# A change to a kernel

A Trainium2 kernel in Tile for eight cores. Each change is traced through the code before it is run; then its result is given, and at the end why.

## The inputs

From the reference program:

~~~python
kernel_name = 'mk_macaron_d1_jaxref_r8_27e66d'
~~~

The reference program's inputs, by name, type and shape, before any split over the cores:

~~~text
L0_attn_x: bfloat16 [8, 256, 256]
L0_attn_w_q: bfloat16 [256, 256]
L0_attn_w_k: bfloat16 [256, 256]
L0_attn_w_v: bfloat16 [256, 256]
L0_attn_w_o: bfloat16 [256, 256]
L0_attn_gate: bfloat16 [1]
L0_attn_memories: bfloat16 [4, 256, 256]
L0_attn_memory_norms: bfloat16 [4, 256]
L0_ffn_w_gate: bfloat16 [256, 64]
L0_ffn_w_shared_up: bfloat16 [256, 128]
L0_ffn_w_shared_down: bfloat16 [64, 256]
L0_ffn_w_up: bfloat16 [64, 256, 64]
L0_ffn_w_down: bfloat16 [64, 32, 256]
~~~

## The kernel

This version passes the check below.

~~~python
import concourse.tile as tile
from concourse import bass, mybir
from concourse.replica_groups import get_cc_xor_peer_info
from contextlib import ExitStack
BF = mybir.dt.bfloat16
F32 = mybir.dt.float32
ACT = mybir.ActivationFunctionType
OP = mybir.AluOpType
AX = mybir.AxisListType
GROUPS = [list(range(8))]
def input_shard_spec():
    return {"L0_attn_x": (("core_a", "core_b", "hbm"), None, None)}
class K:
    def __init__(self, tc, ins, outs):
        self.turn = 0
        self.tc, self.nc, self.outs = tc, tc.nc, outs
        self.ins = {k: v[tuple(slice(None) for _ in v.shape)] for k, v in ins.items()}
    def ps(self, shape, dtype=F32, name="ps", b=None):
        if b is None:
            k, self.turn = self.turn, (self.turn + 1) % 8
        else:
            k = (self.base + b) % 8
        return self.psum.tile(shape, dtype, name=name, tag=f"b{k}")
    def mm(self, out, lhsT, rhs, start, stop=True):
        return self.nc.tensor.matmul(out, lhsT, rhs, start=start, stop=stop, skip_group_check=True)
    def loads(self):
        nc, ins = self.nc, self.ins
        W = self.wp
        self.x0 = W.tile([128, 2, 256], BF, name="x0")
        nc.sync.dma_start(out=self.x0[:], in_=ins["L0_attn_x"].flatten_outer_dims().rearrange("(t p) c -> p t c", p=128))
        self.wg = W.tile([128, 2, 64], BF, name="wg")
        nc.scalar.dma_start(out=self.wg[:], in_=ins["L0_ffn_w_gate"].rearrange("(p j) e -> p j e", j=2))
        self.wut, self.wu, self.wd = [], [], []
        up = ins["L0_ffn_w_up"].rearrange("(a e) (p j) h -> a p e (j h)", a=2, j=4)
        for q in range(8):
            if q % 2 == 0:
                t2 = W.tile([128, 8, 4, 64], BF, name=f"wu{q}")
                for a in range(2):
                    nc.sync.dma_start(out=t2[64 * a:64 * a + 64].rearrange("p e j h -> p e (j h)"), in_=up[a, :, 4 * q:4 * q + 8, :])
            self.wut.append(t2[:, 4 * (q % 2):4 * (q % 2) + 4])
            self.wu.append(W.tile([128, 4, 2, 4, 32], BF, name=f"wr{q}"))
        self.wsu = W.tile([128, 4, 128], BF, name="wsu")
        for a in range(2):
            nc.sync.dma_start(out=self.wsu[64 * a:64 * a + 64], in_=ins["L0_ffn_w_shared_up"].rearrange("(p j) e -> p j e", j=4))
        self.wsd = W.tile([128, 256], BF, name="wsd")
        nc.vector.memset(self.wsd[64:128, :], 0.0)
        nc.sync.dma_start(out=self.wsd[0:64, :], in_=ins["L0_ffn_w_shared_down"])
        down = ins["L0_ffn_w_down"].rearrange("(a q e) h c -> a (e h) q c", a=2, e=4)
        for q in range(2):
            t = W.tile([128, 2, 4, 256], BF, name=f"wd{q}")
            for a in range(2):
                nc.sync.dma_start(out=t[:, a], in_=down[a, :, 4 * q:4 * q + 4, :])
            self.wd.append(t)
        self.wn = {n: W.tile([128, 2, 256], BF, name="n" + n) for n in ("w_q", "w_k", "w_v", "w_o")}
        for n in ("w_q", "w_k", "w_v"):
            self.load_weight(n)
        self.gate = W.tile([128, 1], BF, name="gate")
        nc.sync.dma_start(out=self.gate[:], in_=ins["L0_attn_gate"].unsqueeze(0).to_broadcast([128, 1]))
        self.nrm = W.tile([4, 256], BF, name="nrm")
        nc.sync.dma_start(out=self.nrm[:], in_=ins["L0_attn_memory_norms"])
        self.mem = W.tile([128, 4, 2, 256], BF, name="mem")
    def load_weight(self, n):
        pat = "(p t) c -> p t c" if n == "w_o" else "(t p) c -> p t c"
        self.nc.sync.dma_start(out=self.wn[n][:], in_=self.ins["L0_attn_" + n].rearrange(pat, p=128))
    def load_attention(self):
        self.load_weight("w_o")
        self.nc.sync.dma_start(out=self.mem[:], in_=self.ins["L0_attn_memories"].rearrange("m (t p) e -> p m t e", p=128))
    def relay(self, q):
        eng = self.nc.gpsimd if q in (1, 3, 5, 6, 7) else self.nc.vector
        for v in range(2):
            eng.tensor_copy(out=self.wu[q][:, :, v], in_=self.wut[q][:, :, :, 32 * v:32 * v + 32].rearrange("p e j h -> p j e h"))
    def consts(self):
        nc, C = self.nc, self.cp
        g = nc.gpsimd
        U32 = mybir.dt.uint32
        self.junk = C.tile([128, 512], BF, name="junk")
        nc.vector.memset(self.junk[:].bitcast(U32), 0x3C003C00)
        self.pid = nc.vector.partition_id()
        self.eps = C.tile([128, 1], F32, name="eps")
        nc.vector.memset(self.eps[:], 1e-5)
        self.eps4 = C.tile([128, 1], F32, name="eps4")
        nc.vector.memset(self.eps4[:], 4e-5)
        self.neg1 = C.tile([128, 1], F32, name="neg1")
        nc.vector.memset(self.neg1[:], -1.0)
        one = C.tile([128, 128], F32, name="one")
        g.memset(one[:], 1.0)
        self.ones32 = one
        self.mean32 = C.tile([128, 128], F32, name="mean32")
        nc.vector.memset(self.mean32[:], 1.0 / 256)
        self.id32 = C.tile([128, 128], F32, name="id32")
        g.affine_select(out=self.id32[:], in_=one[:], pattern=[[-1, 128]], compare_op=OP.is_equal, fill=0.0, base=0, channel_multiplier=1)
        tri = C.tile([8, 8], BF, name="tri")
        g.affine_select(out=tri[:], in_=one[0:8, 0:8], pattern=[[1, 8]], compare_op=OP.is_gt, fill=0.0, base=0, channel_multiplier=-1)
        self.id = C.tile([128, 128], BF, name="idb")
        g.tensor_copy(out=self.id[:], in_=self.id32[:])
        self.id2 = C.tile([128, 128], BF, name="id2")
        nc.vector.tensor_scalar_mul(out=self.id2[:], in0=self.id32[:], scalar1=2.0)
        self.um = C.tile([128, 257], BF, name="um")
        g.memset(self.um[:, 128:257], 1.0)
        g.affine_select(out=self.um[:, 0:128], in_=one[:], pattern=[[1, 128]], compare_op=OP.is_gt, fill=0.0, base=0, channel_multiplier=-1)
        self.onesb = self.um[:, 256:257]
        self.tri = tri
        self.wm = C.tile([32, 2, 256], BF, name="wm")
        self.negb = C.tile([128, 128], BF, name="negb")
        nc.vector.memset(self.negb[:], -1.0)
        self.hs = C.tile([128, 256], BF, name="hs")
        nc.vector.memset(self.hs[64:128, :], 0.0)
    def consts2(self):
        nc, C = self.nc, self.cp
        g = nc.gpsimd
        U32 = mybir.dt.uint32
        one = self.ones32
        NEG = -1.0e9
        zero = C.tile([128, 128], BF, name="zero")
        g.memset(zero[:], 0.0)
        self.mqk = C.tile([128, 128], BF, name="mqk")
        self.mkq = C.tile([128, 128], BF, name="mkq")
        g.affine_select(out=self.mqk[:], in_=zero[:], pattern=[[-1, 128]], compare_op=OP.is_ge, fill=NEG, base=0, channel_multiplier=1)
        g.affine_select(out=self.mkq[:], in_=zero[:], pattern=[[1, 128]], compare_op=OP.is_ge, fill=NEG, base=0, channel_multiplier=-1)
        self.aug = C.tile([128, 1], F32, name="aug")
        a4 = C.tile([128, 4], F32, name="a4")
        g.affine_select(out=a4[:], in_=one[:, 0:4], pattern=[[-32, 4]], compare_op=OP.is_equal, fill=0.0, base=-16, channel_multiplier=1)
        self.a4 = a4
        self.wqp = C.tile([128, 2, 16, 32], BF, name="wqp")
        g.memset(self.wqp[:].bitcast(U32), 0)
        self.wkp = C.tile([128, 2, 16, 32], BF, name="wkp")
        g.memset(self.wkp[:].bitcast(U32), 0)
        self.negm = [C.tile([128, n, 4, 32], BF, name=f"negm{k}") for k, n in enumerate((4, 2, 2))]
        for t in self.negm:
            g.memset(t[:].bitcast(U32), 0)
        self.vaug = C.tile([128, 2, 16, 17], BF, name="vaug")
        g.memset(self.vaug[:, :, :, 16], 1.0)
    def bank(self, dtype=F32, name="b", b=None):
        return self.ps([128, 512 if dtype == F32 else 1024], dtype, name=name, b=b)[:]
    def busy(self, p, n):
        for k in range(n):
            self.mm(p, self.id[:], self.junk[:, 0:p.shape[-1]], start=True)
    def warm(self, n):
        p = self.bank(name="wu")
        for k in range(n):
            self.mm(p, self.junk[:, 0:128], self.junk[:], start=(k == 0))
    def attn_weights(self, names, b=None):
        nc, C = self.nc, self.cp
        ps = {}
        for n in names:
            src = self.wn[n]
            q = self.bank(BF, name="wT", b=b)
            p = q[:, 0:512].rearrange("p (j c) -> p j c", j=2)
            for j in range(2):
                for t in range(2):
                    blk = src[:, t, j::2] if n != "w_o" else src[:, t, j * 128:(j + 1) * 128]
                    nc.tensor.transpose(p[:, j, t * 128:(t + 1) * 128], blk, self.id[:])
            if n == "w_v":
                self.nT = C.tile([128, 2, 4], BF, name="nT")
                self.nTs = C.tile([128, 2, 4], BF, name="nTs")
                for t in range(2):
                    nc.tensor.transpose(q[:, 512 + 4 * t:516 + 4 * t], self.nrm[:, t * 128:(t + 1) * 128], self.id[0:4, 0:4])
                norms = q[:, 512:520].rearrange("p (t m) -> p t m", t=2)
            ps[n] = p
        def evacuate():
            for n, p in ps.items():
                if n == "w_q":
                    self.wqT = C.tile([128, 2, 256], BF, name="wqT")
                    nc.scalar.activation(out=self.wqp[:, :, :, 0:16], in_=p.rearrange("p j (h d) -> p j h d", d=16), func=ACT.Copy, scale=0.25)
                    nc.scalar.copy(out=self.wqT[:], in_=p)
                elif n == "w_k":
                    nc.scalar.copy(out=self.wkp[:, :, :, 0:16], in_=p.rearrange("p j (h d) -> p j h d", d=16))
                elif n == "w_v":
                    self.wvT = C.tile([128, 2, 256], BF, name="wvT")
                    nc.scalar.copy(out=self.wvT[:], in_=p)
                    nc.scalar.copy(out=self.nT[:], in_=norms)
                    nc.scalar.activation(out=self.nTs[:], in_=norms, func=ACT.Copy, scale=1.0 / 256)
                else:
                    self.woT = C.tile([128, 2, 256], BF, name="woT")
                    nc.scalar.copy(out=self.woT[:].rearrange("p j (c t) -> p j t c", t=2), in_=p.rearrange("p j (t c) -> p j t c", t=2))
        return evacuate
    def gates(self):
        nc, C = self.nc, self.cp
        self.g = C.tile([128, 2], F32, name="g")
        nc.scalar.activation(out=self.g[:, 0:1], in_=self.gate[:], func=ACT.Exp, scale=-1.0)
        nc.scalar.activation(out=self.g[:, 1:2], in_=self.gate[:], func=ACT.Exp, scale=1.0)
    def finish_gates(self):
        nc = self.nc
        nc.vector.tensor_reduce(out=self.aug[:], in_=self.a4[:], axis=AX.X, op=OP.add)
        nc.vector.tensor_scalar_add(out=self.g[:], in0=self.g[:], scalar1=1.0)
        nc.vector.reciprocal(out=self.g[:], in_=self.g[:])
    def stats(self, x, t):
        nc, S = self.nc, self.sp
        if t == 0:
            self.st = S.tile([128, 2, 6], F32, name="st")
            self.mv = S.tile([128, 2, 2], F32, name="mv")
            self.rs = S.tile([128, 2], F32, name="rs")
        nc.vector.bn_stats(out=self.st[:, t, :], in_=x)
        nc.vector.bn_aggr(out=self.mv[:, t, :], in_=self.st[:, t, :])
    def rstd(self, t, eps=None):
        nc = self.nc
        nc.scalar.activation(out=self.rs[:, t:t + 1], in_=self.mv[:, t, 1:2], func=ACT.Ln, bias=(eps or self.eps)[:])
        nc.scalar.activation(out=self.rs[:, t:t + 1], in_=self.rs[:, t:t + 1], func=ACT.Exp, scale=-0.5)
    def xhat(self, out, x, mv, rs, t):
        self.nc.vector.tensor_scalar(out=out, in0=x, scalar1=mv[:, t, 0:1], scalar2=rs[:, t:t + 1], op0=OP.subtract, op1=OP.mult)
    def raw_transpose(self, x, first):
        nc, S = self.nc, self.sp
        if first:
            p = self.bank(BF, name="xr")
            for t in range(2):
                for j in range(2):
                    nc.tensor.transpose(p[:, 256 * j + 128 * t:256 * j + 128 * t + 128], x[:, t, j::2], self.id[:])
            xr = S.tile([128, 2, 256], BF, name="xr")
            nc.scalar.copy(out=xr[:], in_=p[:, 0:512].rearrange("p (j c) -> p j c", j=2))
            return xr
        xr = S.tile([128, 2, 256], F32, name="xr32")
        ps = [self.bank(name="xr") for t in range(2)]
        for t in range(2):
            for j in range(2):
                nc.tensor.transpose(ps[t][:, 128 * j:128 * j + 128], x[:, t, j::2], self.id32[:])
        for t in range(2):
            nc.scalar.copy(out=xr[:, :, t * 128:(t + 1) * 128], in_=ps[t][:, 0:256].rearrange("p (j c) -> p j c", j=2))
        return xr
    def norm_ffn(self, x):
        nc, S = self.nc, self.sp
        xnb = S.tile([128, 2, 256], BF, name="xnb")
        xT = S.tile([128, 4, 256], BF, name="xT")
        pb = [self.bank(BF, name="xTp") for t in range(2)]
        for t in range(2):
            self.xhat(xnb[:, t], x[t], self.mv, self.rs, t)
            for j in range(4):
                for a in range(2):
                    nc.tensor.transpose(pb[t][64 * a:64 * a + 64, 128 * j:128 * j + 128], xnb[:, t, j::4], self.id[:])
        for t in range(2):
            nc.scalar.copy(out=xT[:, :, t * 128:(t + 1) * 128], in_=pb[t][:, 0:512].rearrange("p (j c) -> p j c", j=4))
        self.hrs = S.tile([128, 2], F32, name="hrs")
        nc.gpsimd.tensor_scalar_mul(out=self.hrs[:], in0=self.rs[:], scalar1=0.5)
        return xT
    def norm_attn(self, acc, x1):
        nc, S = self.nc, self.sp
        xn = [S.tile([128, 256], BF, name=f"xna{t}") for t in range(2)]
        xT = [S.tile([128, 2, 128], BF, name=f"xTa{t}") for t in range(2)]
        def hat(t):
            self.xhat(xn[t][:], acc[t], self.mv, self.rs, t)
        def half(t):
            nc.vector.tensor_scalar_mul(out=x1[:, t, :], in0=acc[t], scalar1=0.5)
        def transpose(t, p=None):
            p = self.bank(BF, name="xTp", b=7) if p is None else p
            for j in range(2):
                nc.tensor.transpose(p[:, 128 * j:128 * j + 128], xn[t][:, j::2], self.id[:])
            nc.scalar.copy(out=xT[t][:], in_=p[:, 0:256].rearrange("p (j c) -> p j c", j=2))
        return hat, half, transpose, xT
    def logits(self, xr, first, between=None):
        nc, S = self.nc, self.sp
        b = self.bank(name="gate")
        lg = b[:, 0:128].rearrange("p (t e) -> p t e", t=2)
        if first:
            self.ncs = self.cp.tile([128, 64], F32, name="ncs")
            for j in range(2):
                self.mm(b[:, 128:192], self.negb[:], self.wg[:, j, :], start=(j == 0))
        for t in range(2):
            for j in range(2):
                self.mm(lg[:, t, :], xr[:, j, t * 128:(t + 1) * 128] if first else xr[t][:, j, :], (self.wg if first else self.wg32)[:, j, :], start=(not first and t == 0 and j == 0))
        xT = between() if between else None
        if first:
            self.relay(0)
            self.relay(1)
            nc.vector.tensor_copy(out=self.ncs[:], in_=b[:, 128:192])
        z = [S.tile([128, 64], F32, name=f"z{t}") for t in range(2)]
        for t in range(2):
            nc.vector.scalar_tensor_tensor(out=z[t][:], in0=self.ncs[:], scalar=self.mv[:, t, 0:1], in1=lg[:, t, :], op0=OP.mult, op1=OP.add)
        return (xT, z) if between else z
    def best(self, z, t):
        nc, S = self.nc, self.sp
        if t == 0:
            self.top = [S.tile([128, 8], F32, name=f"top{k}") for k in range(2)]
            self.mask = [S.tile([128, 64], BF, name=f"mask{k}") for k in range(2)]
        nc.vector.max(out=self.top[t][:], in_=z)
    def chosen(self, z, t):
        self.nc.vector.tensor_scalar(out=self.mask[t][:], in0=z, scalar1=self.top[t][:, 5:6], scalar2=None, op0=OP.is_ge)
    def open_counts(self, li):
        allc = self.sp.tile([8, 64], BF, name=f"allc{li}")
        stack = ExitStack()
        cc = stack.enter_context(self.tc.collective(replica_groups=GROUPS, shared_outs=[allc[:]], sems=1))
        self.counts = (allc, stack, cc)
    def ffn(self, x, z, xT, li, out_dt, tail):
        nc, S = self.nc, self.sp
        first = li == 0
        allc, stack, cc = self.counts
        hrs = self.hrs
        banks = {}
        h = [S.tile([128, 2, 256], BF, name=f"h{kk}") for kk in range(8)]
        def up(kk, t=None):
            if kk not in banks:
                banks[kk] = [self.bank(name=f"up{a}") for a in range(2)]
            ps, wu = banks[kk], self.wu[kk]
            c0, c1 = (0, 256) if t is None else (128 * t, 128 * t + 128)
            for gv in range(2):
                for j in range(4):
                    for a in range(2):
                        r = slice(64 * a, 64 * a + 64)
                        self.mm(ps[a][:, 256 * gv + c0:256 * gv + c1], wu[r, j, gv].rearrange("p e h -> p (e h)"), xT[r, j, c0:c1], start=(gv == 0 and j == 0 and t != 1), stop=(j == 3))
        def silu(kk, direct=False):
            sg = S.tile([128, 2, 256], BF, name="sg", bufs=3)
            for a in range(2):
                nc.scalar.activation(out=sg[:, a], in_=banks[kk][a][:, 0:256], func=ACT.Silu)
                if direct:
                    nc.vector.tensor_mul(out=h[kk][:, a], in0=sg[:, a], in1=banks[kk][a][:, 256:512])
            if direct:
                return
            vb = S.tile([128, 2, 256], BF, name="vb", bufs=3)
            for a in range(2):
                nc.scalar.copy(out=vb[:, a], in_=banks[kk][a][:, 256:512])
            nc.vector.tensor_mul(out=h[kk][:], in0=sg[:], in1=vb[:])
        if not first:
            self.second()
            up(0, 0)
        s = S.tile([128, 2, 64], F32, name="s")
        top, mask = self.top, self.mask
        ws = S.tile([128, 2, 64], F32, name="ws")
        den = S.tile([128, 2], F32, name="den")
        w = S.tile([128, 2, 64], BF, name="w")
        def count():
            cp = self.bank(name="cp")[0:1, 0:64]
            for t in range(2):
                self.mm(cp, self.onesb, mask[t][:], start=(t == 0))
            cnt = S.tile([1, 64], BF, name=f"cnt{li}")
            nc.vector.tensor_copy(out=cnt[:], in_=cp)
            inc = cc.remote_dma_broadcast_einops(allc[:], cnt[:], remote_sem=cc.sems[0], repeat="R p f -> S (R p) f")
            return inc
        if not first:
            inc = count()
            self.keep()
        if first:
            nc.scalar.preload_act_table_set("silu_and_others")
        for t in range(2):
            nc.scalar.activation(out=s[:, t, :], in_=z[t][:], func=ACT.Tanh, scale=hrs[:, t:t + 1])
        up(0, None if first else 1)
        if first:
            inc = count()
        if first:
            self.relay(2)
            self.relay(3)
            self.relay(5)
            self.relay(6)
        up(1)
        for t in range(2):
            nc.vector.scalar_tensor_tensor(out=ws[:, t, :], in0=s[:, t, :], scalar=1.0000001, in1=mask[t][:], op0=OP.add, op1=OP.mult, accum_out=den[:, t:t + 1])
        nc.vector.reciprocal(out=den[:], in_=den[:])
        for t in range(2):
            nc.vector.tensor_scalar_mul(out=w[:, t, :], in0=ws[:, t, :], scalar1=den[:, t:t + 1])
        if first:
            self.relay(4)
        wbs = S.tile([128, 8, 2, 256], BF, name="wbs")
        def capacity():
            cc.wait_inc(cc.sems[0], inc, acquire=[allc[:]])
            stack.close()
            if tail is not None:
                tail(None, None)
            self.mm(self.pp, self.ind[:].to_broadcast([8, 128]), allc[:].unsqueeze(1).to_broadcast([8, 2, 64]), start=False)
            nc.vector.scalar_tensor_tensor(out=w[:], in0=self.pp, scalar=128.0, in1=w[:], op0=OP.is_lt, op1=OP.mult)
        def spread_weights():
            wm = self.wm
            for a in range(2):
                for t in range(2):
                    nc.tensor.transpose(self.pw[0:32, 256 * a + 128 * t:256 * a + 128 * t + 128], w[:, t, 32 * a:32 * a + 32], self.id[:])
            nc.scalar.copy(out=wm[:].rearrange("e a c -> e (a c)"), in_=self.pw[0:32, 0:512])
            for kk in range(8):
                (nc.gpsimd if kk in (1, 4, 7) else nc.sync).dma_start(out=wbs[:, kk].rearrange("p a c -> p (a c)"), in_=wm[4 * kk:4 * kk + 4].rearrange("e a c -> e (a c)").unsqueeze(1).to_broadcast([4, 32, 512]))
            if first:
                self.load_attention()
                self.consts2()
        def position():
            self.pp = self.bank(name="pp")[:, 0:128].rearrange("p (t e) -> p t e", t=2)
            self.pw = self.bank(BF, name="pw")
            self.mm(self.pp[:, 0, :], self.um[:, 0:128], mask[0][:], start=True, stop=False)
            self.mm(self.pp[:, 1, :], self.um[:, 128:256], mask[0][:], start=False, stop=False)
            self.mm(self.pp[:, 1, :], self.um[:, 0:128], mask[1][:], start=False, stop=False)
        if not first:
            position()
            silu(0, True)
            capacity()
        up(2)
        if not first:
            spread_weights()
        if first:
            silu(0, True)
        if first:
            position()
        silu(1, True)
        up(3)
        if first:
            self.relay(7)
            self.wg32 = self.cp.tile([128, 2, 64], F32, name="wg32")
            nc.gpsimd.tensor_copy(out=self.wg32[:], in_=self.wg[:])
            self.ind = self.cp.tile([8, 1], BF, name="ind")
            nc.vector.tensor_copy(out=self.ind[:], in_=self.tri[:, bass.ds(self.pid, 1)])
        silu(2, True)
        if first:
            capacity()
        up(4)
        if first:
            spread_weights()
        def weigh(kk):
            (nc.gpsimd if not first and kk in (0, 2, 4) else nc.vector).tensor_mul(out=h[kk][:], in0=h[kk][:], in1=wbs[:, kk])
        silu(3, True)
        up(5)
        silu(4, True)
        up(6)
        weigh(0)
        silu(5, True)
        up(7)
        weigh(1)
        silu(6)
        weigh(2)
        self.base = self.turn
        sh = [self.bank(name=f"sh{a}") for a in range(2)]
        for j in range(4):
            for a in range(2):
                r = slice(64 * a, 64 * a + 64)
                self.mm(sh[a][0:64, 0:256], self.wsu[r, j, 64 * a:64 * a + 64], xT[r, j, :], start=(j == 0), stop=(j == 3))
        weigh(3)
        silu(7)
        if first:
            evacuate = self.attn_weights(["w_k", "w_q", "w_v"])
        acc = [self.bank(name=f"acc{t}")[:, 0:256] for t in range(2)]
        sgs = S.tile([64, 256], BF, name="sgs")
        nc.scalar.activation(out=sgs[:], in_=sh[1][0:64, 0:256], func=ACT.Silu)
        nc.scalar.preload_act_table_set("natural_log_exp_and_others")
        if first:
            self.gates()
            evacuate()
        for kk in (4, 5, 6):
            weigh(kk)
        nc.vector.tensor_mul(out=self.hs[0:64, :], in0=sgs[:], in1=sh[0][0:64, 0:256])
        weigh(7)
        if first:
            for t in range(2):
                self.mm(acc[t], self.id2[:], x[:, t, :], start=True, stop=False)
        def down(kk, t):
            for m in range(2):
                self.mm(acc[t], h[kk][:, m, t * 128:(t + 1) * 128], self.wd[kk // 4][:, m, kk % 4, :], start=(not first and kk == 0 and m == 0), stop=(kk == 7 and m == 1))
        y = S.tile([128, 2, 256], out_dt, name=f"y{li}")
        if not first:
            for kk in range(6):
                down(kk, 0)
            for kk in range(3):
                down(kk, 1)
        for t in range(2):
            for kk in range(0 if first else (6, 3)[t], 8):
                down(kk, t)
                if kk == 6:
                    self.mm(acc[t], self.hs[:, t * 128:(t + 1) * 128], self.wsd[:], start=False, stop=False)
                if t == 1 and kk == 6 and first:
                    norm[2](0)
            if first:
                if t == 0:
                    pre = [self.ps([128, 4, 128], name="sc", b=k) for k in (0, 1, 4)]
                    blocks = self.mqk[:].unsqueeze(1).to_broadcast([128, 4, 128])
                    nc.vector.tensor_copy(out=pre[0][:], in_=blocks)
                if t == 1:
                    self.attn_weights(["w_o"], 5)()
                self.stats(acc[t], t)
                self.rstd(t, self.eps4)
                if t == 0:
                    self.finish_gates()
                    norm = self.norm_attn(acc, y)
                    norm[0](0)
                    norm[1](0)
                    for p in pre[1:]:
                        nc.scalar.copy(out=p[:], in_=blocks)
            else:
                nc.vector.scalar_tensor_tensor(out=y[:, t, :], in0=acc[t], scalar=0.5, in1=x[:, t, :], op0=OP.mult, op1=OP.add)
                tail(y, t)
        if first:
            return self.attention(norm, y, pre)
        return acc, y
    def attention(self, norm, x1, pre):
        nc, S = self.nc, self.sp
        hat, half, transpose, xT = norm
        ROWS = [slice(32 * j, 32 * j + 32) for j in range(4)]
        B2, B3, B4, B5, B6, B0, B1, B7 = range(8)
        q = [S.tile([128, 4, 128], BF, name=f"q{t}") for t in range(2)]
        k = [S.tile([128, 4, 128], BF, name=f"k{t}") for t in range(2)]
        qa = [S.tile([128, n, 128], BF, name=f"qa{c}") for c, n in enumerate((4, 2, 2))]
        pr = [[S.tile([128, 4, 128], BF, name=f"pr{c}{j}") for j in range(4)] for c in range(3)]
        loc = [S.tile([128, 16, 16], BF, name=f"loc{t}") for t in range(2)]
        sb, eb = {}, {}
        def project(w, t, b):
            p = self.ps([128, 4, 128], name="pj", b=b)
            for i in range(4):
                for j in range(2):
                    self.mm(p[:, i, :], w[:, j, 4 * i:4 * i + 4, :].rearrange("p a b -> p (a b)"), xT[t][:, j, :], start=(i == 0 and j == 0))
            return p
        def take(o, p, vector=False):
            if vector:
                nc.vector.tensor_scalar_add(out=o, in0=p, scalar1=self.aug[:])
            else:
                nc.scalar.activation(out=o, in_=p, func=ACT.Identity, bias=self.aug[:])
        def mask(into, c, j, b, m):
            p = self.ps([128, 4, 128], name="sc", b=b)
            into[c, j] = p
            o = p[:] if c == 0 else p[:, 1::2, :]
            n = 4 if c == 0 else 2
            self.mm(o, self.id[:], m[:].unsqueeze(1).to_broadcast([128, n, 128]), start=True, stop=False)
        def s_score(c, js):
            if c == 0:
                for i in range(4):
                    for j in js:
                        r = ROWS[j]
                        self.mm(sb[c, j][:, i, :], q[0][r, i, :], k[0][r, i, :], start=False)
                return
            for i in range(2):
                for kt in range(2):
                    for j in js:
                        r, e = ROWS[j], 2 * (c - 1) + i
                        self.mm(sb[c, j][:, 2 * i + kt, :], q[1][r, e, :], k[kt][r, e, :], start=False)
        def rowmax(c, js):
            for j in js:
                p = sb[c, j][:] if c == 0 else sb[c, j][:].rearrange("p (i a) b -> p i (a b)", i=2)
                nc.vector.tensor_reduce(out=self.negm[c][:, :, j, 16], in_=p, axis=AX.X, op=OP.max, negate=True)
        def fold(c, b):
            n = 4 if c == 0 else 2
            shared = not isinstance(b, int)
            p = b if shared else self.ps([128, n, 128], name="qa", b=b)
            self.mm(p[:, 0:n, :], self.id[:], q[0][:] if c == 0 else q[1][:, 2 * c - 2:2 * c, :], start=True, stop=False)
            for i in range(n):
                self.mm(p[:, i, :], self.negm[c][:, i].rearrange("p a b -> p (a b)"), self.id[:], start=False)
            return lambda: nc.scalar.copy(out=qa[c][:], in_=p[:, 0:n, :])
        def e_score(c, js, banks=None):
            if banks:
                for j, b in zip(js, banks):
                    eb[c, j] = self.ps([128, 4, 128], name="sc", b=b)
            for i in range(4 if c == 0 else 2):
                for kt in range(1 if c == 0 else 2):
                    for j in js:
                        r = ROWS[j]
                        self.mm(eb[c, j][:, i if c == 0 else 2 * i + kt, :], k[kt][r, i if c == 0 else 2 * (c - 1) + i, :], qa[c][r, i, :], start=(c < 2 and i == 0 and kt == 0))
        def exps(c, js):
            for j in js:
                nc.scalar.activation(out=pr[c][j][:], in_=eb[c, j][:], func=ACT.Exp)
        def affine(c):
            for j in range(4):
                blk = pr[c][j][:] if c == 0 else pr[c][j][:, 1::2, :]
                nc.gpsimd.affine_select(out=blk, in_=blk, pattern=[[0, 4 if c == 0 else 2], [1, 128]], compare_op=OP.is_ge, fill=0.0, base=0, channel_multiplier=-1)
        def values(c, av, start, js=range(4)):
            n = 4 if c == 0 else 2
            for j in js:
                for i in range(n):
                    h = 4 * (i if c == 0 else 2 * (c - 1) + i) + j
                    for kt in range(1 if c == 0 else 2):
                        self.mm(av[:, h, :], pr[c][j][:, i if c == 0 else 2 * i + kt, :], self.vaug[:, kt, h, :], start=(start and j == 0 and i == 0 and kt == 0))
        def divide(t, av, hs):
            rs = S.tile([128, 16], F32, name=f"rsum{t}")
            n = hs.stop - hs.start
            nc.vector.reciprocal(out=rs[:, hs], in_=av[:, hs, 16])
            nc.vector.tensor_mul(out=loc[t][:, hs, :], in0=av[:, hs, 0:16], in1=rs[:, hs].unsqueeze(2).to_broadcast([128, n, 16]))
        for j in range(3):
            sb[0, j] = pre[j]
        pk = project(self.wkp, 0, B5)
        take(k[0][:], pk[:], True)
        pq = project(self.wqp, 0, B4)
        hat(1)
        take(q[0][:], pq[:])
        half(1)
        mask(sb, 0, 3, B0, self.mqk)
        vp = self.ps([128, 2, 256], name="vpp", b=B5)
        def v_project(t):
            for j in range(2):
                self.mm(vp[:, t, :], xT[t][:, j, :], self.wvT[:, j, :], start=(t == 0 and j == 0))
        xhl = [[S.tile([128, 256], BF, name=f"xhl{t}{k}") for k in range(2)] for t in range(2)]
        xr = [S.tile([128, 2, 2, 128], BF, name=f"xr{t}") for t in range(2)]
        def parts(t):
            nc.gpsimd.tensor_copy(out=xhl[t][0][:], in_=x1[:, t, :])
            nc.gpsimd.tensor_sub(out=xhl[t][1][:], in0=x1[:, t, :], in1=xhl[t][0][:])
        def turn(t, p):
            for m in range(2):
                for j in range(2):
                    nc.tensor.transpose(p[:, m, j, :], xhl[t][m][:, j::2], self.id[:])
        for t in range(2):
            parts(t)
        both = self.bank(BF, name="both", b=B7)
        xp = both[:, 256:768].rearrange("p (m j c) -> p m j c", m=2, j=2)
        turn(0, xp)
        v_project(0)
        transpose(1, both)
        nc.scalar.copy(out=xr[0][:], in_=xp)
        qf = self.ps([128, 2, 256], name="qf", b=B1)
        nc.vector.memset(qf[:], 1.0)
        s_score(0, range(4))
        pk = project(self.wkp, 1, B4)
        take(k[1][:], pk[:])
        pq = project(self.wqp, 1, B7)
        take(q[1][:], pq[:])
        rowmax(0, range(4))
        for t in range(2):
            for m in range(2):
                for j in range(2):
                    self.mm(qf[:, m, t * 128:(t + 1) * 128], self.wqT[:, j, m * 128:(m + 1) * 128], xT[t][:, j, :], start=False)
        sig = S.tile([128, 2, 256], BF, name="sig")
        sums = S.tile([128, 2], F32, name="sums")
        em = S.tile([128, 2, 256], F32, name="em")
        nc.scalar.activation(out=em[:], in_=qf[:], func=ACT.Exp, bias=self.neg1[:])
        for d in range(2):
            nc.vector.scalar_tensor_tensor(out=sig[:, d, :], in0=em[:, d, :], scalar=1.0, in1=qf[:, d, :], op0=OP.min, op1=OP.max, accum_out=sums[:, d:d + 1])
        shl = [S.tile([128, 2], BF, name=f"shl{m}") for m in range(2)]
        nc.gpsimd.tensor_copy(out=shl[0][:], in_=sums[:])
        nc.gpsimd.tensor_sub(out=shl[1][:], in0=sums[:], in1=shl[0][:])
        v_project(1)
        nc.scalar.activation(out=self.vaug[:, :, :, 0:16], in_=vp[:].rearrange("p t (h d) -> p t h d", d=16), func=ACT.Copy, scale=self.g[:, 1:2])
        SB = [B4, B2, B3, B7]
        for j in range(4):
            mask(sb, 1, j, SB[j], self.mqk)
        s_score(1, range(4))
        fold(0, B6)()
        rowmax(1, [0, 1])
        rec = S.tile([128, 8], F32, name="rec")
        mx = S.tile([128, 1], F32, name="mx")
        we = S.tile([128, 4], F32, name="we")
        wsum = S.tile([128, 1], F32, name="wsum")
        coef = S.tile([128, 2, 4], BF, name="coef")
        wogs = [S.tile([128, 2, 64], BF, name=f"wog{m}") for m in range(2)]
        p = self.ps([128, 4, 128], name="sc", b=B0)
        eb[0, 2] = p
        self.busy(p[:].rearrange("p a b -> p (a b)"), 2)
        for j, b in ((0, B6), (1, B1), (3, B5)):
            eb[0, j] = self.ps([128, 4, 128], name="sc", b=b)
        e_score(0, range(4))
        rp = self.bank(name="rp", b=B4)
        rl = rp[:, 64:68]
        for t in range(2):
            for d in range(2):
                self.mm(rp[:, 4 * t:4 * t + 4], sig[:, d, t * 128:(t + 1) * 128], self.nT[:, d, :], start=(t == 0 and d == 0))
        for m in range(2):
            for d in range(2):
                self.mm(rl, shl[m][:, d:d + 1].to_broadcast([128, 128]), self.nTs[:, d, :], start=False)
        exps(0, [0, 1])
        rowmax(1, [2])
        nc.vector.tensor_reduce(out=mx[:], in_=rl, axis=AX.X, op=OP.max, negate=True)
        nc.vector.tensor_scalar_max(out=rec[:], in0=rp[:, 0:8], scalar1=1e-6)
        exps(0, [2])
        nc.scalar.activation(out=we[:], in_=rl, func=ACT.Exp, bias=mx[:], accum_out=wsum[:])
        rowmax(1, [3])
        SB = [B2, B3, B4, B7]
        p = self.ps([128, 4, 128], name="sc", b=B2)
        sb[2, 0] = p
        self.busy(p[:].rearrange("p a b -> p (a b)"), 1)
        self.mm(p[:, 1::2, :], self.id[:], self.mqk[:].unsqueeze(1).to_broadcast([128, 2, 128]), start=True, stop=False)
        mask(sb, 2, 1, B3, self.mqk)
        s_score(2, (0, 1))
        fold(1, B6)()
        exps(0, [3])
        affine(0)
        for j in (2, 3):
            mask(sb, 2, j, SB[j], self.mqk)
        s_score(2, (2, 3))
        rowmax(2, [0])
        nc.vector.reciprocal(out=rec[:], in_=rec[:])
        nc.vector.reciprocal(out=wsum[:], in_=wsum[:])
        rowmax(2, [1])
        nc.vector.tensor_scalar(out=we[:], in0=we[:], scalar1=wsum[:], scalar2=self.g[:, 0:1], op0=OP.mult, op1=OP.mult)
        rowmax(2, [2])
        nc.vector.tensor_mul(out=coef[:], in0=rec[:].rearrange("p (t m) -> p t m", t=2), in1=we[:].unsqueeze(1).to_broadcast([128, 2, 4]))
        rowmax(2, [3])
        EB = [B1, B0, B6, B5]
        e_score(1, (0, 1), EB[0:2])
        e_score(1, (2, 3), EB[2:4])
        exps(1, range(4))
        affine(1)
        self.open_counts(1)
        self.every = [S.tile([128, 7, 256], BF, name=f"every{t}") for t in range(2)]
        for e in self.every:
            nc.gpsimd.memset(e[:].bitcast(mybir.dt.uint32), 0)
        av0f = self.bank(name="av0", b=B2)
        av0 = av0f[:, 0:272].rearrange("p (h d) -> p h d", d=17)
        values(0, av0, True)
        wog = av0f[:, 384:512].rearrange("p (d e) -> p d e", d=2)
        for d in range(2):
            for t in range(2):
                self.mm(wog[:, d, :], self.wn["w_o"][:, t, d * 128:(d + 1) * 128], self.wg[:, t, :], start=False)
        cpn = []
        for t in range(2):
            p = self.ps([128, 4, 128], name="cpn", b=(B3, B4)[t])
            for m in range(4):
                self.mm(p[:, m, :], coef[:, t, m:m + 1].to_broadcast([128, 128]), self.id[:], start=(m == 0))
            cpn.append(p)
        fold(2, B7)()
        for j in range(4):
            mask(eb, 2, j, EB[j], self.mkq)
        e_score(2, range(4))
        cb = [S.tile([128, 4, 128], BF, name=f"cb{t}") for t in range(2)]
        sgc = [S.tile([128, 2, 4, 128], BF, name=f"sgc{t}") for t in range(2)]
        nc.vector.tensor_copy(out=cb[0][:], in_=cpn[0][:])
        nc.scalar.copy(out=cb[1][:], in_=cpn[1][:])
        exps(2, range(4))
        av1f = self.bank(name="av1", b=B3)
        av1 = av1f[:, 0:272].rearrange("p (h d) -> p h d", d=17)
        comb = [self.ps([128, 2, 128], name=f"comb{t}", b=(B7, EB[0])[t]) for t in range(2)]
        cT = [S.tile([128, 2, 128], BF, name=f"cT{t}") for t in range(2)]
        ops = [self.bank(name="op", b=(B4, EB[2])[t]) for t in range(2)]
        def spread(t):
            for d in range(2):
                nc.vector.tensor_mul(out=sgc[t][:, d], in0=cb[t][:], in1=sig[:, d:d + 1, t * 128:(t + 1) * 128].to_broadcast([128, 4, 128]))
        def residual(t):
            nc.scalar.copy(out=ops[t][:, 0:256], in_=x1[:, t, :])
        def memory(t, dts=range(2)):
            for dt in dts:
                for m in range(4):
                    for d in range(2):
                        self.mm(comb[t][:, dt, :], self.mem[:, m, d, dt * 128:(dt + 1) * 128], sgc[t][:, d, m, :], start=(dt == 0 and m == 0 and d == 0), stop=False)
        def locT(t, dt):
            self.mm(comb[t][:, dt, :], loc[t][:, 8 * dt:8 * dt + 8, :].rearrange("p a b -> p (a b)"), self.id[:], start=False)
        def plain_logits(t):
            for m in range(2):
                for j in range(2):
                    self.mm(lg[t], xr[t][:, m, j, :], self.wg[:, j, :], start=(m == 0 and j == 0), stop=False)
        def output(t):
            for dt in range(2):
                self.mm(ops[t][:, 0:256], cT[t][:, dt, :], self.woT[:, dt, :], start=False, stop=(dt == 1))
        def output_logits(t):
            for m in range(2):
                for dt in range(2):
                    self.mm(lg[t], cT[t][:, dt, :], wogs[m][:, dt, :], start=False)
        spread(0)
        divide(0, av0, slice(0, 16))
        spread(1)
        residual(0)
        residual(1)
        memory(0)
        values(1, av1, True)
        locT(0, 0)
        locT(0, 1)
        nc.vector.tensor_copy(out=wogs[0][:], in_=wog)
        divide(1, av1, slice(0, 8))
        nc.vector.tensor_copy(out=cT[0][:], in_=comb[0][:])
        memory(1, (0,))
        values(2, av1, False)
        divide(1, av1, slice(8, 16))
        nc.vector.tensor_sub(out=wogs[1][:], in0=wog, in1=wogs[0][:])
        memory(1, (1,))
        output(0)
        locT(1, 0)
        locT(1, 1)
        nc.scalar.copy(out=cT[1][:], in_=comb[1][:])
        lg = [self.bank(name="lg", b=b)[:, 0:64] for b in (EB[1], B7)]
        z = [S.tile([128, 64], F32, name=f"z{t}") for t in range(2)]
        def gate(t):
            nc.vector.scalar_tensor_tensor(out=z[t][:], in0=self.ncs[:], scalar=self.mv[:, t, 0:1], in1=lg[t], op0=OP.mult, op1=OP.add)
            self.best(z[t][:], t)
        self.stats(ops[0][:, 0:256], 0)
        self.rstd(0)
        plain_logits(0)
        output_logits(0)
        gate(0)
        output(1)
        xp = self.bank(BF, name="xp", b=B2)[:, 0:512].rearrange("p (m j c) -> p m j c", m=2, j=2)
        turn(1, xp)
        nc.scalar.copy(out=xr[1][:], in_=xp)
        idle = self.bank(name="idle", b=B3)
        xn = [S.tile([128, 256], BF, name=f"xnb{t}") for t in range(2)]
        xT = S.tile([128, 4, 256], BF, name="xT")
        x2 = S.tile([128, 2, 256], F32, name="x2")
        self.hrs = S.tile([128, 2], F32, name="hrs")
        def hat2(t):
            self.xhat(xn[t][:], ops[t][:, 0:256], self.mv, self.rs, t)
        def norm(t, copy):
            p = self.bank(BF, name="xTp", b=(B3, EB[3])[t])
            for j in range(4):
                for a in range(2):
                    nc.tensor.transpose(p[64 * a:64 * a + 64, 128 * j:128 * j + 128], xn[t][:, j::4], self.id[:])
            copy(out=xT[:, :, t * 128:(t + 1) * 128], in_=p[:, 0:512].rearrange("p (j c) -> p j c", j=4))
        self.stats(ops[1][:, 0:256], 1)
        self.rstd(1)
        nc.scalar.preload_act_table_set("silu_and_others")
        self.chosen(z[0][:], 0)
        hat2(0)
        hat2(1)
        self.busy(idle, 2)
        plain_logits(1)
        output_logits(1)
        norm(0, nc.vector.tensor_copy)
        def second():
            norm(1, nc.scalar.copy)
            gate(1)
            self.chosen(z[1][:], 1)
            nc.gpsimd.tensor_scalar_mul(out=self.hrs[:], in0=self.rs[:], scalar1=0.5)
        self.second = second
        def keep():
            for t in range(2):
                nc.vector.tensor_copy(out=x2[:, t, :], in_=ops[t][:, 0:256])
        self.keep = keep
        self.turn = (self.base + B1) % 8
        return x2, xT, z
    def tail(self, y, t):
        nc = self.nc
        if y is None:
            self.tail_stack = ExitStack()
            self.cc = self.tail_stack.enter_context(self.tc.collective(replica_groups=GROUPS, shared_outs=[e[:] for e in self.every], sems=2))
            return
        every, cc = self.every[t], self.cc
        def peer(arm, core, bit):
            return get_cc_xor_peer_info(core, bit, node_id_4=arm.node_id_4)
        for arm in self.tc.SwitchCoreId([mybir.EngineType.Pool], n=128):
            rank = arm.logical % 8
            if rank:
                p = peer(arm, arm.logical, rank)
                cc.remote_dma(every[:, rank - 1, :], y[:, t, :], remote_sem=cc.sems[t], pid=p.peer_pid, routing_id=p.peer_routing_id, dma_engine_mask=p.peer_dma_mask)
            else:
                if t == 0:
                    cc.wait_entry_barrier(synchronizes=[every[:]])
                total = sum(bin(peer(arm, arm.logical + r, r).peer_dma_mask).count("1") for r in range(1, 8))
                cc.wait_inc(cc.sems[t], total, acquire=[every[:]])
        out = self.outs[0][:, :, :].rearrange("r (t p) c -> p r t c", p=128)
        nc.sync.dma_start(out=out[:, 0, t, :], in_=y[:, t, :])
        nc.scalar.dma_start(out=out[:, 1:5, t, :], in_=every[:, 0:4, :])
        nc.sync.dma_start(out=out[:, 5:8, t, :], in_=every[:, 4:7, :])
        if t == 1:
            self.tail_stack.close()
    def body(self):
        nc = self.nc
        nc.scalar.preload_act_table_set("natural_log_exp_and_others")
        self.open_counts(0)
        self.loads()
        self.consts()
        with self.tc.psum_pool(name="ps", bufs=1) as self.psum:
            self.warm(4)
            for t in range(2):
                self.stats(self.x0[:, t, :], t)
                self.rstd(t)
            xr = self.raw_transpose(self.x0, True)
            self.warm(2)
            xT = self.norm_ffn([self.x0[:, t, :] for t in range(2)])
            z = self.logits(xr, True)
            for t in range(2):
                self.best(z[t][:], t)
            for t in range(2):
                self.chosen(z[t][:], t)
            x2, xT, z = self.ffn(self.x0, z, xT, 0, F32, None)
            self.ffn(x2, z, xT, 1, BF, self.tail)
    def run(self):
        tc, nc = self.tc, self.nc
        with tc.sbuf_pool(name="w", bufs=1) as self.wp, tc.sbuf_pool(name="c", bufs=1) as self.cp, \
                tc.sbuf_pool(name="s", bufs=1) as self.sp:
            with tc.manual_schedule():
                self.body()
def kernel(tc, ins, outs):
    K(tc, ins, outs).run()
~~~

## The check

Each version is built for the chip and then run in the instruction-level simulator with its race detector on. The run must end, and the outputs must be finite and agree with the reference within bounds. A version can fail by a data race, a semaphore race, a deadlock, NaN or inf, wrong values, a read of memory that it has not written, or a refusal by the build. The simulator fills memory that was never written with NaN and refuses most reads of bytes that still belong to an earlier tile. Tile gives a tile its slot at its first write; tiles of one tag take their slots in the order in which the code first writes them, while other ready work may be reordered; a deadlock over slots is found when the kernel is built.

## Change 1, to the kernel above

~~~diff
--- before.py
+++ after.py
@@ -12,11 +12,13 @@
     return {"L0_attn_x": (("core_a", "core_b", "hbm"), None, None)}
 class K:
     def __init__(self, tc, ins, outs):
-        self.turn = 0
+        self.turn, self.hold = 0, None
         self.tc, self.nc, self.outs = tc, tc.nc, outs
         self.ins = {k: v[tuple(slice(None) for _ in v.shape)] for k, v in ins.items()}
     def ps(self, shape, dtype=F32, name="ps", b=None):
         if b is None:
+            if self.turn == self.hold:
+                self.turn = (self.turn + 1) % 8
             k, self.turn = self.turn, (self.turn + 1) % 8
         else:
             k = (self.base + b) % 8
@@ -316,7 +318,10 @@
         den = S.tile([128, 2], F32, name="den")
         w = S.tile([128, 2, 64], BF, name="w")
         def count():
-            cp = self.bank(name="cp")[0:1, 0:64]
+            turn = self.turn
+            self.cpp = self.bank(name="cpp")
+            self.hold = turn
+            cp = self.cpp[0:1, 384:448]
             for t in range(2):
                 self.mm(cp, self.onesb, mask[t][:], start=(t == 0))
             cnt = S.tile([1, 64], BF, name=f"cnt{li}")
@@ -344,8 +349,6 @@
         nc.vector.reciprocal(out=den[:], in_=den[:])
         for t in range(2):
             nc.vector.tensor_scalar_mul(out=w[:, t, :], in0=ws[:, t, :], scalar1=den[:, t:t + 1])
-        if first:
-            self.relay(4)
         wbs = S.tile([128, 8, 2, 256], BF, name="wbs")
         def capacity():
             cc.wait_inc(cc.sems[0], inc, acquire=[allc[:]])
@@ -359,15 +362,16 @@
             for a in range(2):
                 for t in range(2):
                     nc.tensor.transpose(self.pw[0:32, 256 * a + 128 * t:256 * a + 128 * t + 128], w[:, t, 32 * a:32 * a + 32], self.id[:])
-            nc.scalar.copy(out=wm[:].rearrange("e a c -> e (a c)"), in_=self.pw[0:32, 0:512])
+            nc.vector.tensor_copy(out=wm[:].rearrange("e a c -> e (a c)"), in_=self.pw[0:32, 0:512])
+            self.hold = None
             for kk in range(8):
                 (nc.gpsimd if kk in (1, 4, 7) else nc.sync).dma_start(out=wbs[:, kk].rearrange("p a c -> p (a c)"), in_=wm[4 * kk:4 * kk + 4].rearrange("e a c -> e (a c)").unsqueeze(1).to_broadcast([4, 32, 512]))
             if first:
                 self.load_attention()
                 self.consts2()
         def position():
-            self.pp = self.bank(name="pp")[:, 0:128].rearrange("p (t e) -> p t e", t=2)
-            self.pw = self.bank(BF, name="pw")
+            self.pp = self.cpp[:, 0:128].rearrange("p (t e) -> p t e", t=2)
+            self.pw = self.cpp[:, 128:384].bitcast(BF)
             self.mm(self.pp[:, 0, :], self.um[:, 0:128], mask[0][:], start=True, stop=False)
             self.mm(self.pp[:, 1, :], self.um[:, 128:256], mask[0][:], start=False, stop=False)
             self.mm(self.pp[:, 1, :], self.um[:, 0:128], mask[1][:], start=False, stop=False)
@@ -376,13 +380,13 @@
             silu(0, True)
             capacity()
         up(2)
+        if first:
+            silu(0, True)
+            position()
+            self.relay(4)
+        silu(1, True)
         if not first:
             spread_weights()
-        if first:
-            silu(0, True)
-        if first:
-            position()
-        silu(1, True)
         up(3)
         if first:
             self.relay(7)
@@ -394,10 +398,10 @@
         if first:
             capacity()
         up(4)
-        if first:
-            spread_weights()
         def weigh(kk):
             (nc.gpsimd if not first and kk in (0, 2, 4) else nc.vector).tensor_mul(out=h[kk][:], in0=h[kk][:], in1=wbs[:, kk])
+        if first:
+            spread_weights()
         silu(3, True)
         up(5)
         silu(4, True)
@@ -439,10 +443,9 @@
         if not first:
             for kk in range(6):
                 down(kk, 0)
-            for kk in range(3):
-                down(kk, 1)
-        for t in range(2):
-            for kk in range(0 if first else (6, 3)[t], 8):
+            down(0, 1)
+        for t in range(2):
+            for kk in range(0 if first else (6, 1)[t], 8):
                 down(kk, t)
                 if kk == 6:
                     self.mm(acc[t], self.hs[:, t * 128:(t + 1) * 128], self.wsd[:], start=False, stop=False)
~~~

### Trace

1. Hunks in the diff's order.
- `__init__`: adds `self.hold = None`.
- `ps`: an unnumbered request skips bank `hold`.
- `count`: one fp32 bank `cpp` is kept; `cp` becomes `cpp[0:1, 384:448]`.
- `relay(4)` leaves its old place.
- `spread_weights`: the copy to `wm` moves from ScalarE to VectorE; `hold` is then cleared.
- `position`: `pp` is `cpp[:, 0:128]`, and `pw` is `cpp[:, 128:384].bitcast(BF)`.
- Order: in layer 0, `silu(0)`, `position`, `relay(4)`, `silu(1)`; in layer 1, `spread_weights` comes after `silu(1)`.
- `weigh` is defined before the layer 0 `spread_weights` call.
- Layer 1 `down`: one early block for t=1 instead of three.

2. Extents in `cpp`. The row is 512 fp32, 2048 bytes. `pp` takes bytes 0 to 511, `pw` 512 to 1535 (256 fp32 = 512 bf16), and `cp` 1536 to 1791. `pw[0:32, 0:512]` fills exactly 512 columns: `256 * a + 128 * t` gives starts 0, 128, 256, 384. The three do not overlap, and the start of `pw` is even in bytes and 4-byte aligned. The bitcast narrows a unit-step slice, so it stays one run per partition. Bounds close.

3. Does sharing the bank damage an accumulation? The Trainium skill's PSUM page says that a matmul with `first_mm` clears the bits of the whole bank over the quadrants it writes, and that a 2-byte transpose does so too. Sequence per layer: `cp` with `start=(t == 0)`, then its second matmul adding, adjacent in PE order. Then `position`: `pp[:, 0]` with `start=True` clears all four quadrants. The bits cleared for `cp` do no harm, because its sum is complete and clearing leaves data. `pp[:, 1]` with `um[:, 128:256]` finds clear bits and overwrites; the third matmul adds. `capacity` adds `self.ind` × `allc` with `start=False`. Between `position` and `capacity`, PE runs `up(3)` in layer 0 and nothing new in layer 1, all in other banks.

4. Can the `pw` transposes come before the `capacity` matmul and clear its bits? They read `w`, which is written by `scalar_tensor_tensor(out=w[:], in0=self.pp, ...)`, which reads the result of that matmul. The dataflow puts them last. Overwritten bytes are only those of `pw`. A group-check refusal for the transposes is also to be asked about, since `transpose` passes no `skip_group_check`. The matmuls into `cpp` all go through `mm`, which passes `skip_group_check=True`, so likely no group is open then.

5. Bank conflicts inside `cpp`. The DVE read `tensor_copy(out=cnt[:], in_=cp)` and the later PE `position` touch one bank of one tile. Tile serialises a same-bank pair of engines within a tensor, so the PE waits for the read. The read of `pp` by the DVE precedes the transposes through `w`. The `wm` copy follows all four transposes. No pair remains unordered.

6. Bank turns, layer 0. `warm` 0, `raw_transpose` 1, `warm` 2, `norm_ffn` 3 and 4, `logits` 5. `up(0)` takes 6, 7; `count` takes 0 and sets hold=0; `up(1)` 1, 2; `up(2)` 3, 4; `up(3)` 5, 6; `up(4)` 7, then turn 0 equals hold, so 1. Is each old tile read earlier in the code? Bank 6: `silu(0)` stands before `up(3)`. Bank 7: same. Bank 1: `silu(1)` stands before `up(3)`, hence before `up(4)`. The new place of `silu(1)`, before `up(3)`, keeps this. `up(5)` 2, 3 needs `silu(1)`, `silu(2)`; `up(6)` 4, 5 needs `silu(2)`, `silu(3)`; `up(7)` 6, 7 needs `silu(3)`, `silu(4)`. All stand earlier. Turn is 0.

7. After that `base` is 0: `sh` 0 and 1. Bank 0 held `cpp`, last read by the `wm` copy in `spread_weights`, long before; bank 1 held `up(4)`, read by `silu(4)`. The three `wT` take 2, 3, 4 (`up(5)`, `up(6)` first half; `silu(6)` is earlier). `acc` takes 5 and 6; bank 6 held `up(7)`, read by `silu(7)` before. `norm[2](0)` takes bank 7, also `up(7)`. `base + 2..7` match the old relative layout: formerly base was 1 with `up(7)` on 7 and 0, i.e. base+6 and +7. The attention code uses only relative numbers and `hold` is None, so it is unchanged.

8. Layer 1. `self.turn = (self.base + B1) % 8` with B1=6 gives 6. `up(0)` takes 6 and 7: bank 6 was `comb[1]`, read into `cT[1]`; bank 7 was `lg[1]`, read by `gate(1)` inside `second()`, called before `up(0, 0)`. `count` takes 0, formerly `xp`, copied to `xr[1]`. `up(1)` takes 1 and 2: the `xTp` read by `norm(0)`, and `ops[0]`, read by `keep()` before. `up(2)` takes 3 and 4: `xTp` of `norm(1)` and `ops[1]`, both read. `up(3)` takes 5 and 6: `lg[0]`, and `up(0)` read by `silu(0)`.

9. `hold` is cleared in `spread_weights` before `up(3)`, so `up(4)` takes 7 and 0. Is `cpp` still needed? Its last access is the `wm` copy, already in the code; Tile makes the new tile wait. `up(5)` 1, 2; `up(6)` 3, 4; `up(7)` 5, 6; `sh` 7, 0 after `silu(4)`; `acc` 1, 2 after `silu(5)`. No first write waits for a later read, so no slot cycle.

10. `relay(4)` writes `wu[4]`. Its only reader is `up(4)`, after `up(3)`; the relay still stands before. `wut[4]` was loaded in `loads`. Closed by order.

11. The `wm` copy on VectorE reads bf16 PSUM and writes bf16 SBUF; the PSUM page allows any dtype on reads at an element-aligned address. `wm` partitions 0 to 31 feed the eight `wbs` DMAs as before. In layer 1 the VectorE queue has the `w` update, `silu(1)` multiplies, then this copy. `silu(1)` needs `up(1)` and ACT only; the transposes need `w`. No cycle. `weigh(0)` comes after the `wbs` DMAs in both layers.

12. `down`, layer 1: t=0 runs kk 0 to 5, then 6, the shared part, 7. For t=1, `down(0, 1)` starts the group, then kk 1 to 7 with the shared part after 6. Each block occurs once, and `start` is true only at kk=0, m=0. The intervening t=0 matmuls are in another bank, and `tail(y, 0)` reads only `acc[0]` through `y`.

13. Semaphores: `inc`, `wait_inc` and `stack.close()` keep their counts and relative order; neither collective is moved.

14. Weighing. The riskiest access is the transposes into `pw` beside the accumulated `pp`, closed by the dependence through `scalar_tensor_tensor(out=w[:], in0=self.pp...`. A small doubt remains over the bitcast of a sliced PSUM view. No fault was found; the forecast is a pass.

Verdict before the run: it passes the check (chance of passing: 88 in 100).

### Result

The version passed the check.

## Why change 1 passed

A near version deadlocked:

~~~text
concourse.bass_interp.DeadlockException: Deadlock detected!
Tile up1_405 (needed by I-407, InstMatmult from kernel.py::25) is waiting for a slot of tag 'b0' of pool 'ps' (bufs=1); all of that tag's slots are held by cpp_301.
If the tiles on a line above must be live at the same time, raise bufs= for their tag or give some of them another tag.
Core 0, ins I-408, InstMatmult from kernel.py::25 deadlocked waiting for instruction I-407, InstMatmult from kernel.py::25 to start in instruction I-408
Core 0, ins I-409, InstMatmult from kernel.py::25 deadlocked waiting for instruction I-408, InstMatmult from kernel.py::25 to start in instruction I-409
~~~

From that version to this one:

~~~diff
--- before.py
+++ after.py
@@ -13,9 +13,11 @@
 class K:
     def __init__(self, tc, ins, outs):
-        self.turn = 0
+        self.turn, self.hold = 0, None
         self.tc, self.nc, self.outs = tc, tc.nc, outs
         self.ins = {k: v[tuple(slice(None) for _ in v.shape)] for k, v in ins.items()}
     def ps(self, shape, dtype=F32, name="ps", b=None):
         if b is None:
+            if self.turn == self.hold:
+                self.turn = (self.turn + 1) % 8
             k, self.turn = self.turn, (self.turn + 1) % 8
         else:
@@ -317,5 +319,7 @@
         w = S.tile([128, 2, 64], BF, name="w")
         def count():
+            turn = self.turn
             self.cpp = self.bank(name="cpp")
+            self.hold = turn
             cp = self.cpp[0:1, 384:448]
             for t in range(2):
@@ -360,4 +364,5 @@
                     nc.tensor.transpose(self.pw[0:32, 256 * a + 128 * t:256 * a + 128 * t + 128], w[:, t, 32 * a:32 * a + 32], self.id[:])
             nc.vector.tensor_copy(out=wm[:].rearrange("e a c -> e (a c)"), in_=self.pw[0:32, 0:512])
+            self.hold = None
             for kk in range(8):
                 (nc.gpsimd if kk in (1, 4, 7) else nc.sync).dma_start(out=wbs[:, kk].rearrange("p a c -> p (a c)"), in_=wm[4 * kk:4 * kk + 4].rearrange("e a c -> e (a c)").unsqueeze(1).to_broadcast([4, 32, 512]))
~~~

The place nearest to breaking is the slot of `cpp` in layer 0. `count()` takes bank 0 for it, and its last users are the `self.pw` transposes and the copy to `wm` in `spread_weights()`, written after `up(4)`. With plain rotation `up(1)` takes 1 and 2, `up(2)` 3 and 4, `up(3)` 5 and 6, and `up(4)` 7 and 0. Its second tile therefore asks for tag `b0`, which has one buffer, while `cpp` is still live.

The near version met this: `up1_405` waits for `b0`, held by `cpp_301`. The message names the pair; that this is layer 0's `up(4)` follows from the rotation. The release needs code that comes later, behind the blocked matmuls on TensorE, so the wait never ends.

`self.hold = turn` with `if self.turn == self.hold:` makes `up(4)` take 7 and 1. Bank 1 held `up(1)`, whose reader `silu(1, True)` is written before `up(3)`. In layer 1 `spread_weights()` runs before `up(3)`, so `self.hold = None` is set in time and `up(4)` takes 7 and 0 after the last use of `cpp`.

The deciding rule is from the message and the slot rule stated under the check: first writes follow code order, and one buffer serves one live tile; and under `tc.manual_schedule()` each engine keeps the order written, so a release that needs later code on TensorE stays behind the blocked matmuls.

The trace in hindsight. The forecast was right. Step 6 decided it: "then turn 0 equals hold, so 1", and it checked that `silu(1)` comes before `up(4)`. Step 9 closes the layer 1 side with the early clearing of `hold`.

Step 14 ranked the transposes into `pw` as the riskiest access, whereas the near version broke at the slot of `cpp`, which step 6 had already closed. The pass settles the doubt over the bitcast of a sliced PSUM view for the build and simulator; a chip run is not run.

To carry over. When a change keeps one PSUM tile live across a rotating set of single-buffer tags, count the rotation up to the tile's last use in each layer. Check that no request lands on its tag before that use, and that each tile shifted by a skip finds its new bank already read.
